# A change to a kernel

A Trainium2 kernel in raw Bass. Each change is traced through the code before it is run; then its result is given, and at the end why.

## The inputs

The reference program's inputs, by name, type and shape:

~~~text
x: float32 [128, 64, 128]
ctx_1024: float32 [128, 64, 128]
mask_1x1xSxS2_ik0: int32 [1, 1, 64, 64]
L0_attn_Wq: float32 [128, 128]
L0_attn_Wk: float32 [128, 128]
L0_attn_Wv: float32 [128, 128]
L0_attn_Wo: float32 [128, 128]
L0_xattn_Wq: float32 [128, 128]
L0_xattn_bq: float32 [128]
L0_xattn_Wk: float32 [128, 128]
L0_xattn_bk: float32 [128]
L0_xattn_Wv: float32 [128, 128]
L0_xattn_bv: float32 [128]
L0_xattn_Wo: float32 [128, 128]
L0_xattn_bo: float32 [128]
L0_ffn_gate_W: float32 [8, 128]
L0_ffn_gate_b: float32 [8]
L0_ffn_wi_W: float32 [512, 128]
L0_ffn_wi_b: float32 [512]
L0_ffn_wo_W: float32 [128, 512]
L0_ffn_wo_b: float32 [128]
L0_ffn_lora_A: float32 [8, 4, 128]
L0_ffn_lora_B: float32 [8, 512, 4]
L1_attn_Wq: float32 [128, 128]
L1_attn_bq: float32 [128]
L1_attn_Wk: float32 [128, 32]
L1_attn_bk: float32 [32]
L1_attn_Wv: float32 [128, 32]
L1_attn_bv: float32 [32]
L1_attn_Wc: float32 [32, 64]
L1_attn_We: float32 [64, 32]
L1_attn_Wo: float32 [128, 128]
L1_attn_bo: float32 [128]
L1_attn_gamma: float32 [128]
L1_attn_beta: float32 [128]
L1_xattn_Wq: float32 [128, 128]
L1_xattn_Wkv: float32 [256, 128]
L1_xattn_Wout: float32 [128, 128]
L1_xattn_lna_g: float32 [128]
L1_xattn_lna_b: float32 [128]
L1_xattn_lnb_g: float32 [8]
L1_xattn_lnb_b: float32 [8]
L1_xattn_Wqh: float32 [8, 8]
L1_xattn_bqh: float32 [8]
L1_xattn_Wkh: float32 [8, 8]
L1_xattn_bkh: float32 [8]
L1_xattn_Wvh: float32 [8, 8]
L1_xattn_bvh: float32 [8]
L1_xattn_theta: float32 []
L1_xattn_threshold: float32 []
L1_xattn_factor: float32 []
L1_xattn_temp: float32 []
L1_ffn_cn_w1: float32 [128, 128]
L1_ffn_cn_b1: float32 [128]
L1_ffn_cn_w2: float32 [128, 64]
L1_ffn_cn_b2: float32 [64]
L1_ffn_cn_w3: float32 [64, 32]
L1_ffn_cn_b3: float32 [32]
L1_ffn_cn_w4: float32 [32, 1]
L1_ffn_cn_b4: float32 [1]
L1_ffn_gc_w1: float32 [128, 64]
L1_ffn_gc_b1: float32 [64]
L1_ffn_gc_w2: float32 [64, 32]
L1_ffn_gc_b2: float32 [32]
L1_ffn_gc_w3: float32 [32, 1]
L1_ffn_gc_b3: float32 [1]
L1_ffn_adaptive_range: float32 [1]
L2_attn_m1_in_w: float32 [512, 128]
L2_attn_m1_conv_w: float32 [256, 4]
L2_attn_m1_conv_b: float32 [256]
L2_attn_m1_xproj_w: float32 [40, 256]
L2_attn_m1_dt_w: float32 [256, 8]
L2_attn_m1_dt_b: float32 [256]
L2_attn_m1_Alog: float32 [256, 16]
L2_attn_m1_D: float32 [256]
L2_attn_m1_out_w: float32 [128, 256]
L2_attn_m2_in_w: float32 [512, 128]
L2_attn_m2_conv_w: float32 [256, 4]
L2_attn_m2_conv_b: float32 [256]
L2_attn_m2_xproj_w: float32 [40, 256]
L2_attn_m2_dt_w: float32 [256, 8]
L2_attn_m2_dt_b: float32 [256]
L2_attn_m2_Alog: float32 [256, 16]
L2_attn_m2_D: float32 [256]
L2_attn_m2_out_w: float32 [128, 256]
L2_attn_norm_g: float32 [128]
L2_attn_norm_b: float32 [128]
L2_attn_ffn_g: float32 [128]
L2_attn_ffn_b: float32 [128]
L2_attn_ff1_w: float32 [512, 128]
L2_attn_ff1_b: float32 [512]
L2_attn_ff2_w: float32 [128, 512]
L2_attn_ff2_b: float32 [128]
L2_xattn_Wq: float32 [128, 512]
L2_xattn_Wk: float32 [128, 512]
L2_xattn_Wv: float32 [128, 512]
L2_xattn_Wo: float32 [512, 128]
L2_xattn_bo: float32 [128]
L2_ffn_w_router: float32 [128]
L2_ffn_W_qkv: float32 [384, 128]
L2_ffn_W_out: float32 [128, 128]
L2_ffn_g1: float32 [128]
L2_ffn_g2: float32 [128]
L2_ffn_W1: float32 [341, 128]
L2_ffn_W2: float32 [341, 128]
L2_ffn_W3: float32 [128, 341]
L3_attn_W_qkv: float32 [128, 4096]
L3_attn_W_out: float32 [2048, 128]
L3_xattn_wq_w: float32 [128, 128]
L3_xattn_wq_b: float32 [128]
L3_xattn_wk_w: float32 [128, 128]
L3_xattn_wk_b: float32 [128]
L3_xattn_wv_w: float32 [128, 128]
L3_xattn_wv_b: float32 [128]
L3_xattn_out_w: float32 [128, 128]
L3_xattn_out_b: float32 [128]
L3_ffn_router_w: float32 [128, 8]
L3_ffn_w1: float32 [8, 128, 256]
L3_ffn_w2: float32 [8, 256, 128]
~~~

## The kernel

This version passes the check below. Parts that the changes do not touch are left out, as marked.

~~~python
import math
from contextlib import ExitStack
import numpy as np
import concourse.bass as bass
from concourse import mybir
from concourse.alu_op_type import AluOpType as ALU
F32 = mybir.dt.float32
BF16 = mybir.dt.bfloat16
I32 = mybir.dt.int32
ACT = mybir.ActivationFunctionType
AX = mybir.AxisListType.X
P = 128
D = 128
S = 64
TPG = 4
GT = TPG * P
SPG = GT // S
BIG = 1e30
class Core:
    def __init__(self, nc, ctx, groups):
# ... lines 21 to 33 left out
        self.ident = sb("ident", [P, P])
        self.ones = sb("ones", [P, P])
class Weights:
# ... lines 37 to 40 left out
        C.ahead[name] = self
    def start(self, sp):
        for to, of in self.loads:
            sp.dma_start(to, of).then_inc(self.loaded, 16)
# ... lines 45 to 69 left out
def fill_wait(C, bank, times):
    for _ in range(times):
        C.nc.tensor.matmul(bank[:, 0:P], C.ident[:], C.ident[:], start=True, stop=True)
def load_x(C, x, constants):
    nc = C.nc
    with ExitStack() as ctx:
# ... lines 76 to 83 left out
        def _(sp):
# ... lines 85 to 87 left out
            sp.dma_start(C.ident[:], constants["ident"]).then_inc(loaded, 16)
# ... lines 89 to 111 left out
    def __init__(self, C, sc, eps, second=None):
        self.C, self.eps, self.second = C, eps, second
        self.shifted, self.rooted = sc.sem("shifted_var"), sc.sem("rooted_var")
    def dve(self, dve):
        C, nc = self.C, self.C.nc
# ... lines 117 to 143 left out
        self.C, self.eps, self.mean_square = C, eps, mean_square
        self.shifted, self.rooted = sc.sem("shifted_var"), sc.sem("rooted_var")
    def dve(self, dve):
        C, nc = self.C, self.C.nc
# ... lines 148 to 167 left out
NH, HD = 16, 8
NB = NH // 2
RG, HR = 4, 4
UT = 2
UPG = TPG // UT
VW = HD + 1
HV = NB * HD
WHOLE, ODD_HEADS = slice(0, HR), slice(1, HR, 2)
TABLE_TERMS = dict(
    rope=[(g, 0, WHOLE) for g in range(RG)] + [(g, n, ODD_HEADS) for n in (1, 2) for g in range(RG)],
    ctx=[(2 * pair + e, n, WHOLE) for pair in range(RG // 2) for n in range(3) for e in range(2)],
    mask=[(g, 0, WHOLE) for g in range(RG)])
def attn16_table(C, name, mode, W, kT_dram=None):
# ... lines 181 to 184 left out
    USEQ = UT * 2
# ... lines 186 to 188 left out
    with ExitStack() as ctx:
# ... lines 190 to 194 left out
        hmask = sb("hmask", [P, HR])
# ... lines 196 to 211 left out
        kbd = sb("kbd", [P, USEQ, HR, S])
        vbd = sb("vbd", [P, 2, USEQ, NB, 2, VW])
        s1, mx = sb("s1", [P, 2, RG, UT * HR, S]), sb("mx", [P, RG, UT * HR])
# ... lines 215 to 217 left out
        ps_s, ps_t = ps("ps_s", [P, RG, UT * HR * S]), ps("ps_t", [P, 2, 4 * P])
# ... lines 219 to 221 left out
        t_out, t_in, t_on = ps_t[:, 0, 0:UC], ps_t[:, 1, 0:UC], ps_t[:, 1, UC:2 * UC]
        t_rank = ps_t[:, 0, UC:2 * UC]
# ... lines 224 to 256 left out
        def _(sp):
            for to, of in loads:
                sp.dma_start(to[:], of).then_inc(loaded, 16)
# ... lines 260 to 265 left out
            for to, of in late:
                sp.dma_start(to[:], of).then_inc(late_loaded, 16)
# ... lines 268 to 276 left out
        def _(pe):
            def turn_rows(w):
                pe.wait_ge(xn_ready, w + 1)
                for t in range(UT):
                    last = nc.tensor.transpose(t_in[:, t * P:(t + 1) * P], xn[:, t, :], C.ident[:])
# ... lines 282 to 308 left out
            def rank_rows(w, par, first=False):
# ... lines 310 to 312 left out
                for t in range(UT):
                    last = nc.tensor.transpose(t_rank[:, t * P:(t + 1) * P], bc(s_own[:, par, t:t + 1], [P, P]), C.ident[:])
                last.then_inc(rank_done, 1)
            def scores(w, par):
                if rank:
                    pe.wait_ge(hidden_ready, w + 1)
                    for g in range(RG):
                        nc.tensor.matmul(ps_s[:, g, :], identb[:], bc(hidden[:, par, :, :].unsqueeze(2), [P, UT, HR, S]),
                                         start=True, stop=False, skip_group_check=True)
                else:
                    for g, n, heads in terms:
                        half = slice(S * (g % 2), S * (g % 2) + S)
                        to = ps_s[:, g, :].rearrange("p (t h k) -> p t h k", t=UT, k=S)[:, :, heads, :]
                        of = parts[half, n, HR * g:HR * g + HR, :][:, heads, :]
                        nc.tensor.matmul(to, repb[half, :], bc(of.unsqueeze(1), [S, UT, len(range(HR)[heads]), S]),
                                         start=n == 0, stop=False, skip_group_check=True)
                pe.wait_ge(kbd_ready, w + 1)
                pe.wait_ge(q_ready, w + 1)
                for t in range(UT):
                    for b in range(2):
                        q = 2 * t + b
                        for g in range(RG):
                            r = slice(32 * g, 32 * g + 32)
                            last = nc.tensor.matmul(ps_s[S * b:S * b + S, g, t * HR * S:(t + 1) * HR * S],
                                                    qT[r, par, q * S:(q + 1) * S], kbd[r, q, :, :], start=False, stop=True,
                                                    skip_group_check=True)
                last.then_inc(scores_done, 1)
            def turn_probs(par, m):
                for t in range(4):
                    g, h = (m % 2) * 2 + t // 2, (m // 2) * HR + 2 * (t % 2)
                    last = nc.tensor.transpose(ps_t[:, m % 2, t * P:(t + 1) * P],
                                               s1[:, par, g, h:h + 2, :].rearrange("p h k -> p (h k)"), C.ident[:])
                last.then_inc(pT_done, 1)
            def weigh_values(w, par):
# ... lines 347 to 349 left out
                for m in range(2 * UT):
                    for t in range(4):
                        n = (m % 2) * 4 + t
                        for b in range(2):
                            last = nc.tensor.matmul(
                                o_acc[S * b:S * b + S, m // 2, 2 * n:2 * n + 2, :].rearrange("p h v -> p (h v)"),
                                pT[:, m, t, S * b:S * b + S],
                                vbd[:, par, 2 * (m // 2) + b, n, :, :].rearrange("p e v -> p (e v)"), start=True, stop=True)
                last.then_inc(pv_done, 1)
            def turn_output(w):
                pe.wait_ge(on_ready, w + 1)
                for t in range(UT):
                    last = nc.tensor.transpose(t_on[:, t * P:(t + 1) * P], on[:, t, :], C.ident[:])
# ... lines 363 to 434 left out
        def _(act):
# ... lines 436 to 443 left out
            def rows_copy(w, par):
                act.wait_ge(xT_done, w + 1)
                nc.scalar.activation(xnT[:, par, :], t_in, ACT.Copy).then_inc(xT_ready, 1)
            def key_copy(w, first=False):
                if not rope:
# ... lines 449 to 453 left out
                    else:
                        last = nc.scalar.activation(kf[:], ps_b[:, 0:UC], ACT.Copy)
                    last.then_inc(k_read, 1)
            def query_copy(w, par):
                if not rope:
                    act.wait_ge(q_done, w + 1)
                    if cross:
                        last = nc.scalar.activation(qT[:, par, :], ps_a[:, 0:UC], ACT.Identity,
                                                    scale=1.0 if mask else HD ** -0.5, bias=bq[:, 0:1])
                    else:
                        last = nc.scalar.activation(qT[:, par, :], ps_a[:, 0:UC], ACT.Copy)
# ... lines 465 to 468 left out
            def output_copy(w):
# ... lines 470 to 472 left out
                else:
                    last = nc.scalar.activation(oT[:], tiles(t_on), ACT.Copy)
                last.then_inc(oT_ready, 1)
            def probs_copy(w, m):
                act.wait_ge(pT_done, w * 4 + (m + 1))
                nc.scalar.activation(pT[:, m, :, :], ps_t[:, m % 2, :].rearrange("p (t q) -> p t q", q=P),
                                     ACT.Copy).then_inc(pT_ready, 1)
# ... lines 480 to 519 left out
        def _(pool):
            nc.gpsimd.memset(vbd[:], 0.0)
            pool.drain()
            for e in range(2):
                last = nc.gpsimd.memset(vbd[S * e:S * e + S, :, :, :, e, HD:VW], 1.0)
# ... lines 525 to 531 left out
            def diagonal_keys(w):
                pool.wait_ge(kf_ready, w + 1)
                nc.gpsimd.tensor_tensor(kbd[:], bc(seqs(kf[:]).unsqueeze(2), [P, USEQ, HR, S]),
                                        bc(hmask[:].unsqueeze(1).unsqueeze(3), [P, USEQ, HR, S]), ALU.mult).then_inc(kbd_ready, 1)
# ... lines 536 to 593 left out
        def _(dve):
# ... lines 595 to 598 left out
            if rope:
                for w, r in ((wq, wqr), (wk, wkr)):
                    pairs, turned = w[:].rearrange("p (n e) -> p n e", e=2), r[:].rearrange("p (n e) -> p n e", e=2)
                    ts(turned[:, :, 0], pairs[:, :, 1], -1.0, None, ALU.mult)
                    nc.vector.tensor_copy(turned[:, :, 1], pairs[:, :, 0])
                ts(cosq[:], cosT[:], HD ** -0.5, None, ALU.mult)
                ts(sinq[:], sinT[:], HD ** -0.5, None, ALU.mult)
            if cross:
                ts(bq[:], bq[:], 1.0 if mask else HD ** -0.5, None, ALU.mult)
            if rank:
                for w in (wk, wv):
                    ts(w[:], w[:], g1[:, 0:1], None, ALU.mult)
                ts(wq[:], wq[:], g1[:, 0:1], HD ** -0.5, ALU.mult, ALU.mult)
                nc.vector.tensor_copy(identb[:], C.ident[:])
# ... lines 613 to 616 left out
            def prepare_table():
# ... lines 618 to 627 left out
                for x in range(2):
                    tt(repb[:, S * x:S * x + S], C.ident[:, 0:S], C.ident[:, S:2 * S], ALU.add)
# ... lines 630 to 637 left out
            def shift(w, par):
                dve.wait_ge(scores_done, w + 1)
                heads = ps_s[:].rearrange("p g (x k) -> p g x k", k=S)
                nc.vector.tensor_reduce(mx[:], heads, AX, ALU.max)
                dve.drain()
                tt(s1[:, par, :, :, :], heads, bc(mx[:].unsqueeze(3), [P, RG, UT * HR, S]), ALU.subtract).then_inc(shifted, 1)
            def normalise(w):
                dve.wait_ge(pv_done, w + 1)
                nc.vector.reciprocal(rden[:], o_acc[:, :, :, HD])
                dve.drain()
                tt(on[:].rearrange("p t (h e) -> p t h e", e=HD), o_acc[:, :, :, 0:HD],
                   bc(rden[:].unsqueeze(3), [P, UT, NH, HD]), ALU.mult).then_inc(on_ready, 1)
            def diagonal_values(w, par):
                dve.wait_ge(v_done, w + 1)
                for e in range(2):
                    r = slice(S * e, S * e + S)
                    last = nc.vector.tensor_copy(vbd[r, par, :, :, e, 0:HD],
# ... lines 655 to 740 left out
def linear_shapes(W):
    return dict(wq=[P, D], wo=[P, D], we=[S, D], wkT=[32, P], wvT=[32, P], wcT=[S, 32], bq=[P, 1], bk32=[32, 1], bv32=[32, 1],
                bo=[P, D], gamma=[P, D], beta=[P, D], hmask=[P, HR], triu=[P, S])
# ... lines 744 to 748 left out
def attn16_linear(C, name, W):
    nc = C.nc
    UC = UT * P
    USEQ = UT * 2
    NP = HR // 2
    last_unit = C.NG * UPG - 1
    with ExitStack() as ctx:
# ... lines 756 to 760 left out
        bo, hmask, triu = sb("bo", [P, D]), sb("hmask", [P, HR]), sb("triu", [P, S])
        both, bv32w = sb("both", [32, D]), sb("bv32w", [32, P])
# ... lines 763 to 765 left out
        qbd = sb("qbd", [P, 2, USEQ, HR, S])
        vbd = sb("vbd", [P, 2, USEQ, NB, 2, VW])
        s1 = sb("s1", [P, 2, RG, USEQ * NP, S])
# ... lines 769 to 773 left out
        ps_s, ps_a, ps_b = ps("ps_s", [P, RG, 512]), ps("ps_a", [P, 2, UC]), ps("ps_b", [P, 512])
        ps_c, ps_t = ps("ps_c", [P, 512]), ps("ps_t", [P, 512])
# ... lines 776 to 778 left out
        t_in, t_on = ps_a[:, 0, :], ps_t[:, 0:UC]
# ... lines 780 to 798 left out
        def _(pe):
# ... lines 800 to 809 left out
            def turn_rows(w, par, first=False):
# ... lines 811 to 813 left out
                for t in range(UT):
                    last = nc.tensor.transpose(t_in[:, t * P:(t + 1) * P], xn[:, par, t, :], C.ident[:])
# ... lines 816 to 828 left out
            def scores(w, par):
                pe.wait_ge(qbd_ready, w + 1)
                for s in range(USEQ):
                    for e in range(2):
                        for g in range(RG):
# ... lines 834 to 839 left out
            def weigh_values(w, par):
                pe.wait_ge(masked, w + 1)
                pe.wait_ge(vbd_ready, w + 1)
                for t in range(UT):
                    for n in range(NB):
                        for b in range(2):
                            s = 2 * t + b
                            last = nc.tensor.matmul(o_acc[S * b:S * b + S, t, 2 * n:2 * n + 2, :].rearrange("p h v -> p (h v)"),
                                                    s1[:, par, n // NP, s * NP + n % NP, :],
                                                    vbd[:, par, s, n, :, :].rearrange("p e v -> p (e v)"), start=True, stop=True)
                last.then_inc(pv_done, 1)
            def turn_output(w):
                pe.wait_ge(on_ready, w + 1)
                for t in range(UT):
                    last = nc.tensor.transpose(t_on[:, t * P:(t + 1) * P], on[:, t, :], C.ident[:])
# ... lines 855 to 901 left out
        def _(act):
# ... lines 903 to 912 left out
            def rows_copy(w, par):
                act.wait_ge(xT_done, w + 1)
                nc.scalar.activation(xnT[:, par, :], t_in, ACT.Copy).then_inc(xT_ready, 1)
# ... lines 916 to 923 left out
            def output_copy(w):
                act.wait_ge(oT_done, w + 1)
                nc.scalar.activation(oT[:], tiles(t_on), ACT.Copy).then_inc(oT_ready, 1)
# ... lines 927 to 964 left out
        def _(pool):
            nc.gpsimd.memset(vbd[:], 0.0)
            pool.drain()
            for e in range(2):
                last = nc.gpsimd.memset(vbd[S * e:S * e + S, :, :, :, e, HD:VW], 1.0)
# ... lines 970 to 977 left out
            def join_features(w, par, first=False):
# ... lines 979 to 984 left out
                nc.gpsimd.tensor_tensor(qbd[:, par, :, :, :], bc(seqs(feat[:, par, 0, :]).unsqueeze(2), [P, USEQ, HR, S]),
                                        bc(hmask[:].unsqueeze(1).unsqueeze(3), [P, USEQ, HR, S]),
# ... lines 987 to 1004 left out
        def _(dve):
# ... lines 1006 to 1020 left out
            def mask(w, par):
                dve.wait_ge(scores_done, w + 1)
                tt(s1[:, par, :, :, :], ps_s[:].rearrange("p g (x q) -> p g x q", q=S),
                   bc(triu[:].unsqueeze(1).unsqueeze(1), [P, RG, USEQ * NP, S]), ALU.mult).then_inc(masked, 1)
            def diagonal_values(w, par):
                dve.wait_ge(v_done, w + 1)
                for e in range(2):
# ... lines 1028 to 1030 left out
                    last = tt(vbd[r, par, :, :, e, 0:HD], own, bc(bias.unsqueeze(1), [S, USEQ, NB, HD]), ALU.add)
                last.then_inc(vbd_ready, 1)
            def normalise(w):
                dve.wait_ge(pv_done, w + 1)
                ts(rden[:], o_acc[:, :, :, HD], 1e-6, None, ALU.add)
# ... lines 1036 to 1038 left out
                tt(on[:].rearrange("p t (h e) -> p t h e", e=HD), o_acc[:, :, :, 0:HD],
                   bc(rden[:].unsqueeze(3), [P, UT, NH, HD]), ALU.mult).then_inc(on_ready, 1)
# ... lines 1041 to 1108 left out
class Front:
    def __init__(self, C, sc, bank, src, scale, shift):
        self.C, self.nc, self.bank, self.src, self.scale, self.shift = C, C.nc, bank, src, scale, shift
# ... lines 1112 to 1124 left out
    def pe(self, pe, j):
        pe.wait_ge(self.xn_ready, j + 1)
        for p in range(TPG):
            last = self.nc.tensor.transpose(self.bank[:, p * P:(p + 1) * P], self.xn[:, p, :], self.C.ident[:])
        last.then_inc(self.xT_done, 1)
    def act(self, act, j):
        act.wait_ge(self.xT_done, j + 1)
        self.nc.scalar.activation(self.xnT[:], self.bank[:], ACT.Copy).then_inc(self.xT_ready, 1)
# ... lines 1133 to 1143 left out
def gated_ffn(C, name, W):
# ... lines 1145 to 1148 left out
    with ExitStack() as ctx:
# ... lines 1150 to 1164 left out
        def _(sp):
            for to, of in ((w1[:], W["w1"]), (w2[:], W["w2"]), (g[:], W["g"])):
                sp.dma_start(to, of).then_inc(loaded, 16)
# ... lines 1168 to 1241 left out
def lora_ffn(C, name, W):
# ... lines 1243 to 1247 left out
    with ExitStack() as ctx:
# ... lines 1249 to 1281 left out
        def _(pe):
            pe.wait_ge(loaded, n_loaded)
            def turn_rows(j):
                pe.wait_ge(xn_ready, j + 1)
                for p in range(TPG):
                    last = nc.tensor.transpose(ps_j[:, p * P:(p + 1) * P], xn[:, p, :], C.ident[:])
# ... lines 1288 to 1293 left out
            def outputs(i):
                pe.wait_ge(out_read, i + 1)
                for c in range(NF):
# ... lines 1297 to 1299 left out
                    for p in range(TPG):
                        last = nc.tensor.matmul(ps_o[:, p * D:(p + 1) * D], hid[:, c, p * P:(p + 1) * P], wo[:, c, :],
                                                start=c == 0 and p == 0, stop=c == NF - 1, skip_group_check=True)
# ... lines 1303 to 1307 left out
            with pe.Fori(0, C.NG // 2) as i2:
                for h in range(2):
# ... lines 1310 to 1313 left out
                    for p in range(TPG):
                        last = nc.tensor.transpose(ps_l[:, p * P:(p + 1) * P], low[:, p, :, :].rearrange("p c r -> p (c r)"),
                                                   C.ident[:])
# ... lines 1317 to 1326 left out
        def _(act):
            scales.act(act)
            act.wait_ge(loaded, n_loaded)
            def turned(j, h):
                act.wait_ge(xT_done, j + 1)
                nc.scalar.activation(xnT[:, h, :], ps_j[:], ACT.Copy).then_inc(xT_ready, 1)
            turned(0, 0)
            with act.Fori(0, C.NG // 2) as i2:
                for h in range(2):
                    i = i2 * 2 + h
                    act.wait_ge(lowT_done, i + 1)
                    nc.scalar.activation(lowT[:], ps_l[:], ACT.Copy).then_inc(lowT_ready, 1)
                    turned(i + 1, 1 - h)
# ... lines 1340 to 1524 left out
def attn64(C, name, W, groups_of_heads, q_per_kv, kT_dram=None):
# ... lines 1526 to 1540 left out
    with ExitStack() as ctx:
# ... lines 1542 to 1556 left out
        ps_s, ps_t, ps_o = ps("ps_s", [P, 2, GT]), ps("ps_t", [P, UT, GT]), ps("ps_o", [P, UT, GT])
        ps_out, ps_j = ps("ps_out", [P, TPG, D]), ps("ps_j", [P, GT])
        spare = [ps_j[:], ps_o[:, 0, :], ps_o[:, 1, :], ps_t[:, 0, :], ps_t[:, 1, :]]
        bank = [ps_j[:]] + [ps_o[:, n, :] for n in range(MID - 1)] + [ps_j[:]] + [ps_t[:, n, :] for n in range(MID - 1)]
# ... lines 1561 to 1601 left out
        def _(pe):
# ... lines 1603 to 1627 left out
            def turn_rows(g):
                pe.wait_ge(xn_ready, g + 1)
                for p in range(TPG):
                    last = nc.tensor.transpose(ps_j[:, p * P:(p + 1) * P], xn[:, p, :], C.ident[:])
# ... lines 1632 to 1644 left out
            def turn_probs(x, par):
                pe.wait_ge(probs, x + 1)
                for t in range(UT):
                    for j in range(NJ):
                        last = nc.tensor.transpose(ps_t[:, t, j * P:(j + 1) * P],
                                                   s1[:, par, t, 2 * j:2 * j + 2, :].rearrange("p a k -> p (a k)"), C.ident[:])
# ... lines 1651 to 1667 left out
            def project_output(x, u, hg):
                pe.wait_ge(oT_ready, x + 1)
                for t in range(UT):
                    for j in range(NJ):
                        last = nc.tensor.matmul(ps_out[:, UT * u + t, :], oT[:, t, j, :], wo[:, t, hg * NJ + j, :],
                                                start=hg == 0 and u == 0 and t == 0 and j == 0, stop=False, skip_group_check=True)
# ... lines 1674 to 1747 left out
        def take(eng, copy, scaled, kind, n, par, of):
            if kind == "q":
                return scaled(qT[:, par, n, :], of)
            if kind == "k":
                return copy(kT[:, par, n, :], of)
            return copy(val[:, par, n * VSEQ:(n + 1) * VSEQ, :, :].rearrange("p s k d -> p (s k d)"), of)
# ... lines 1754 to 1763 left out
        def _(act):
            scales.act(act, ACT.Exp)
            act_copy = lambda to, of: nc.scalar.activation(to, of, ACT.Copy)
            act_scaled = lambda to, of: nc.scalar.activation(to, of, ACT.Copy, scale=HW ** -0.5)
# ... lines 1768 to 1774 left out
            def rows_copy(g, gpar):
                act.wait_ge(xT_done, g + 1)
                nc.scalar.activation(xnT[:, gpar, :], ps_j[:], ACT.Copy).then_inc(xT_ready, 1)
            def probs_copy(x):
                act.wait_ge(pT_done, x + 1)
                nc.scalar.activation(pT[:].rearrange("p t j q -> p t (j q)"), ps_t[:], ACT.Copy).then_inc(pT_ready, 1)
# ... lines 1781 to 1783 left out
            def output_copy(x):
                act.wait_ge(oT_done, x + 1)
                nc.scalar.activation(oT[:].rearrange("p t j q -> p t (j q)"), ps_o[:], ACT.Copy).then_inc(oT_ready, 1)
# ... lines 1787 to 1832 left out
        def _(dve):
            scales.dve(dve)
            dve_copy = nc.vector.tensor_copy
            dve_scaled = lambda to, of: nc.vector.tensor_scalar(to, of, HW ** -0.5, None, ALU.mult)
# ... lines 1837 to 1907 left out
def coupled_ffn(C, name, W):
# ... lines 1909 to 1915 left out
    with ExitStack() as ctx:
# ... lines 1917 to 1930 left out
        bank = ps("bank", [P, NSET, 2, GT])
# ... lines 1932 to 1951 left out
        def _(pe):
# ... lines 1953 to 1955 left out
            nc.tensor.matmul(sums, C.ones[:], nm_pick[:].rearrange("p n b -> p (n b)"), start=True, stop=False, skip_group_check=True)
            for n in range(C.NT):
                last = nc.tensor.matmul(sums[:, 2 * n:2 * n + 2], C.X[:, n, :], rs_pick[:, n, :], start=False, stop=True,
                                        skip_group_check=True)
            last.then_inc(g_done, 1)
            def global_layer(n, to, w, of):
                pe.wait_ge(g_act, n)
                nc.tensor.matmul(to, w, of, start=True, stop=True).then_inc(g_done, 1)
            def enter(j, q):
# ... lines 1965 to 1967 left out
                for p in range(PT):
                    last = nc.tensor.transpose(bank[:, q, p // TPG, p % TPG * P:(p % TPG + 1) * P], xn[:, j % 2, p, :], C.ident[:])
# ... lines 1970 to 2000 left out
            def leave(q, r):
                pe.wait_ge(updated[q], (r + 1) * CYCLES)
                for p in range(PT):
                    last = nc.tensor.transpose(bank[:, q, p // TPG, p % TPG * P:(p % TPG + 1) * P], cur[:, q, p * P:(p + 1) * P],
                                               C.ident[:])
# ... lines 2006 to 2031 left out
        def _(act):
# ... lines 2033 to 2035 left out
            def enter(q, r):
                act.wait_ge(xT_done[q], r + 1)
                nc.scalar.activation(cur[:, q, :], bank[:, q, :, :].rearrange("p e n -> p (e n)"), ACT.Copy).then_inc(cur_ready[q], 1)
# ... lines 2039 to 2051 left out
            nc.scalar.activation(mean[:], bank[:, NSET - 1, 0, 0:NSEQ], ACT.Copy).then_inc(g_act, 1)
# ... lines 2053 to 2139 left out
def mamba(C, name, W, BC_rows, part_rows):
# ... lines 2141 to 2148 left out
    with ExitStack() as ctx:
# ... lines 2150 to 2174 left out
        bank = (ps_j, ps_k)
# ... lines 2176 to 2196 left out
        both = [P, NHF, GT]
        @block.sync
        def _(sp):
# ... lines 2200 to 2234 left out
            with sp.Fori(*LOOPS[0]) as pair:
                for par in range(2):
                    group(pair * 2 + par, par)
            for par in range(2):
                group(SECOND - 2 + par, par, True)
            with sp.Fori(*LOOPS[1]) as pair:
                for par in range(2):
                    group(pair * 2 + par, par)
# ... lines 2243 to 2246 left out
        def _(pool):
# ... lines 2248 to 2294 left out
            with pool.Fori(0, C.NG - 1) as pair:
                for par in range(2):
                    group(pair * 2 + par, par)
# ... lines 2298 to 2301 left out
        def _(pe):
            pe.wait_ge(loaded, n_loaded)
            pe.wait_ge(prepared, n_prepared)
            def turn(j, second):
                pe.wait_ge(xn_ready, j + 1)
                for p in range(TPG):
                    to = ps_j[:, p * P:(p + 1) * P]
                    if not second:
                        last = nc.tensor.transpose(to, xn[:, p, :], C.ident[:])
# ... lines 2311 to 2357 left out
            def add(of, s):
                for m in range(NHF):
                    last = nc.tensor.matmul(ps_y[:, m, :], C.ident[:], of[:, m, :], start=s == 0, stop=s == NS - 1)
# ... lines 2361 to 2390 left out
            def group(i, par, of, fronts=AHEAD):
                for s in range(AHEAD, NS):
                    front(i + 1, s, 1 - par, True, of[1], of[2])
                    if s == SKIPPED:
                        skip(par, of[0])
                    step(i, s, par)
                for s in range(AHEAD):
                    if s < fronts:
                        front(i + 2, s, par, True, of[2], of[3])
                    step(i + 1, s, 1 - par, (lambda: project(i, of[0])) if s == 0 else None)
# ... lines 2401 to 2410 left out
            with pe.Fori(*LOOPS[0]) as pair:
                for par in range(2):
                    group(pair * 2 + par, par, [0, 0, 0, 0])
            for par in range(2):
                group(SECOND - 2 + par, par, [int(par + n >= 2) for n in range(4)])
            with pe.Fori(*LOOPS[1]) as pair:
                for par in range(2):
                    group(pair * 2 + par, par, [1, 1, 1, 1])
# ... lines 2419 to 2425 left out
        def _(act):
# ... lines 2427 to 2469 left out
            def front(j, s, par, in_loop, second, next_second):
# ... lines 2471 to 2477 left out
                elif s == 5:
# ... lines 2479 to 2481 left out
                    nc.scalar.activation(low[0:64, :], ps_k[0:64, :], ACT.Copy).then_inc(rows_low, 1)
# ... lines 2483 to 2507 left out
            def group(i, par, of):
                for s in range(AHEAD, NS):
                    state(i, s, par, of[0])
                    front(i + 1, s, 1 - par, True, of[1], of[2])
                if not of[0]:
                    first_norm(i)
                act.wait_ge(dt_ready, i + 2)
                state(i + 1, 0, 1 - par, of[1])
                front(i + 2, 0, par, True, of[2], of[3])
                for s in range(1, AHEAD):
                    state(i + 1, s, 1 - par, of[1])
# ... lines 2519 to 2532 left out
            with act.Fori(*LOOPS[0]) as pair:
                for par in range(2):
                    group(pair * 2 + par, par, [0, 0, 0, 0])
            for par in range(2):
                group(SECOND - 2 + par, par, [int(par + n >= 2) for n in range(4)])
            with act.Fori(*LOOPS[1]) as pair:
                for par in range(2):
                    group(pair * 2 + par, par, [1, 1, 1, 1])
# ... lines 2541 to 2544 left out
        def _(dve):
# ... lines 2546 to 2552 left out
            def diagonals(second):
                for m in range(NHF):
                    last = nc.vector.tensor_scalar(diagD[:, m, :], C.ident[:], Dp[:, second, m:m + 1], None, ALU.mult)
# ... lines 2556 to 2635 left out
            with dve.Fori(*LOOPS[0]) as pair:
                for par in range(2):
                    group(pair * 2 + par, par, False)
            for par in range(2):
                group(SECOND - 2 + par, par, False, True)
            with dve.Fori(*LOOPS[1]) as pair:
                for par in range(2):
                    group(pair * 2 + par, par, True)
# ... lines 2644 to 2765 left out
PAIRS = HD // 2
# ... lines 2767 to 2773 left out
def focus_shapes(W):
# ... lines 2775 to 2778 left out
    shapes.update(hmask=[P, HR], wk_rows=[P, 2, 32], vmask=[P, 32], even=[P, 8, GT], pT=[P, RG, GT])
# ... lines 2780 to 2787 left out
def focus_block(C, name, W):
    nc = C.nc
    with ExitStack() as ctx:
# ... lines 2791 to 2804 left out
        hmask, g_km, be_km = col("hmask", HR), col("g_km", HR), col("be_km", HR)
# ... lines 2806 to 2818 left out
        vals = sb("vals", [P, 8, GT])
# ... lines 2820 to 2822 left out
        qs, kbd = sb("qs", [P, GT]), sb("kbd", [P, GT // 32, HR, 32])
        s1, pT = sb("s1", [P, 2, RG, GT]), sb("pT", [P, RG, GT])
        mx = sb("mx", [P, RG, 4 * HR])
        vbd, rden = sb("vbd", [P, GT // 32, RG, HR, HD]), sb("rden", [P, GT])
# ... lines 2827 to 2831 left out
        roped = [kbd[:].rearrange("p a b c -> p (a b c)").rearrange("p (n t) -> p n t", n=4), got[1][:, 0:4, :], vals[:, 4:8, :]]
        ps_s, ps_t, ps_a = ps("ps_s", [P, RG, GT]), ps("ps_t", [P, 2, GT]), ps("ps_a", [P, 2, GT])
# ... lines 2834 to 2878 left out
        def _(pe):
# ... lines 2880 to 2885 left out
            def rope_inputs(e, h, ks, v_bank):
                for n, (plain, turned) in enumerate((("q", turned_q), ("k", turned_k))):
# ... lines 2888 to 2890 left out
                    nc.tensor.matmul(ps_s[:, 2 * n + 1, :], turned[:], h, start=True, stop=True).then_inc(e_done, 1)
                if v_bank is not None:
                    nc.tensor.matmul(v_bank, weights["v"][:], h, start=True, stop=True).then_inc(e_v_done, 1)
            def enter_rows(c):
# ... lines 2895 to 2898 left out
                for t in range(4):
                    last = nc.tensor.transpose(ps_t[:, c % 2, t * P:(t + 1) * P], rows_n[s][:, (c % FCHUNKS) * 4 + t, :],
                                               C.ident[:])
# ... lines 2902 to 2914 left out
            def project(ph, n):
                j, it, ch = job(ph, n)
# ... lines 2917 to 2919 left out
                elif ph["first"]:
                    pe.wait_ge(e_cur, 16 + ch * 2 + 2)
                    pe.wait_ge(e_vals, 8 + ch + 1)
                else:
                    pe.wait_ge(e_cur, 2 * ch + 2)
                    pe.wait_ge(e_vals, ch + 1)
                nc.tensor.matmul(ps_a[:, 0, :], centred_q[:], cur[ch], start=True, stop=True)
                nc.tensor.matmul(ps_a[:, 1, :], centred_k[:], keys[ch], start=True, stop=True).then_inc(qk_done, 1)
            def carry(ph, n):
                j, it, ch = job(ph, n)
                pe.wait_ge(qk_taken, j + 1)
                if it < ITERS - 1:
                    nc.tensor.matmul(ps_a[:, 0, :], weights["kh"][:], keys[ch], start=True, stop=True)
                nc.tensor.matmul(ps_a[:, 1, :], weights["vh"][:], vals[:, ch, :], start=True, stop=True).then_inc(kv_done, 1)
            def variances(ph, n):
                j, _, _ = job(ph, n)
                pe.wait_ge(squared, j + 1)
                for m in range(2):
                    last = nc.tensor.matmul(ps_a[:, m, :], mean8[:], square[:, m, :], start=True, stop=True)
                last.then_inc(var_done, 1)
            def masks(ph, n):
                j, _, _ = job(ph, n)
                if n:
                    pe.wait_ge(scores_read, j)
                for r in range(RG):
                    w = slice(32 * r, 32 * r + FCHUNKS)
                    nc.tensor.matmul(ps_s[:, r, :], short_q[w, :], bc(short_k[w, ph["place"], :].unsqueeze(1), [4, 16, 32]),
                                     start=True, stop=False, skip_group_check=True)
            def scores(ph, n):
                j, _, _ = job(ph, n)
                pe.wait_ge(qk_ready, j + 1)
                for t in range(4):
                    for g in range(4):
                        pair = 4 * t + g
                        for r in range(RG):
                            rr = slice(32 * r, 32 * r + 32)
# ... lines 2956 to 2971 stand in the diff
                if r == 0:
                    pe.wait_ge(exped, 2 * j + 2)
                    pe.wait_ge(v_taken, 2 * j + 2)
                elif r == 1 and j:
                    pe.wait_ge(den_read, j)
                elif r >= 2:
                    pe.wait_ge(pT_ready, 4 * j + r - 1)
                for t in range(4):
                    last = nc.tensor.transpose(ps_t[:, r % 2, t * P:(t + 1) * P], s1[:, j % 2, r, t * P:(t + 1) * P], C.ident[:])
                last.then_inc(pT_done, 1)
            def weigh(ph, n):
                j, _, _ = job(ph, n)
                pe.wait_ge(pT_ready, 4 * j + 4)
                for t in range(4):
                    for g in range(4):
                        q = slice(t * P + 32 * g, t * P + 32 * g + 32)
                        for r in range(RG):
                            rr = slice(32 * r, 32 * r + 32)
                            nc.tensor.matmul(ps_t[rr, 0, q], vbd[:, 4 * t + g, r, :, :].rearrange("p h d -> p (h d)"), pT[:, r, q], start=True, stop=True,
                                             skip_group_check=True)
                for r in range(RG):
                    rr = slice(32 * r, 32 * r + 32)
                    last = nc.tensor.matmul(ps_t[rr, 1, :], vmask[:], pT[:, r, :], start=True, stop=True)
                last.then_inc(out_done, 1)
            def run(ph):
# ... lines 2997 to 3001 left out
                for n in range(2):
                    if n:
                        pe.wait_ge(var_read, first + n)
                    project(ph, n)
                    carry(ph, n)
                    pe.wait_ge(kv_taken, first + n + 1)
                    variances(ph, n)
                masks(ph, 0)
                for t in range(N + 1):
                    j = first + t
                    if t + 2 < N:
                        pe.wait_ge(var_read, j + 2)
                        project(ph, t + 2)
                    if t < N:
                        scores(ph, t)
                    if t:
                        for r in range(RG):
                            turn_probs(ph, t - 1, r)
                    if t + 2 < N:
                        carry(ph, t + 2)
                    if t:
                        weigh(ph, t - 1)
                    if t + 2 < N:
                        pe.wait_ge(kv_taken, j + 3)
                        variances(ph, t + 2)
# ... lines 3027 to 3033 stand in the diff
                cols = slice(0, 2 * ph["chunks"])
                nc.tensor.matmul(ps_a[:, 0, cols], C.ones[:], sums[:].rearrange("p c w -> p (c w)")[:, cols], start=True,
                                 stop=True).then_inc(summed, 1)
            run(PHASES[0])
            ORDER = [(c // 2) + (c % 2) * FCHUNKS for c in range(8)]
            def centre_y(i):
                c = ORDER[i]
                if i == 0:
                    pe.wait_ge(l_chosen, 1)
                else:
                    pe.wait_ge(l_chosen, i + 1)
                if i >= 2:
                    pe.wait_ge(l_scaled, i - 1)
                nc.tensor.matmul(ps_t[:, i % 2, :], centre_row[:], got[0][:, c, :], start=True, stop=True).then_inc(l_centred, 1)
            def variance_y(i):
                pe.wait_ge(l_square, i + 1)
                if i >= 2:
                    pe.wait_ge(l_spread, i - 1)
                nc.tensor.matmul(ps_a[:, i % 2, :], mean_row[:], square[:, i % 2, :], start=True, stop=True).then_inc(l_var, 1)
            def products_y(i):
                pe.wait_ge(l_hat, i + 1)
                pe.wait_ge(l_spread, min(8, i + 1))
                if i >= 2:
                    pe.wait_ge(e_read, 16 + i - 1)
                if i % 2 == 0:
                    rope_inputs(i, hat[i % 2], "q", None)
                else:
                    rope_inputs(i, hat[i % 2], "k", None)
                    pe.wait_ge(l_scaled, i + 1)
                    nc.tensor.matmul(ps_t[:, 1, :], weights["v"][:], hat[i % 2], start=True, stop=True).then_inc(e_v_done, 1)
            centre_y(0)
            variance_y(0)
            for i in range(8):
                if i + 1 < 8:
                    if (i + 1) % 2 == 1 and i + 1 >= 3:
                        pe.wait_ge(e_vals, 8 + (i + 1) // 2)
                    centre_y(i + 1)
                    variance_y(i + 1)
                products_y(i)
            pe.wait_ge(e_vals, 12)
            pe.wait_ge(e_read, 24)
            run(PHASES[1])
            for c in range(FCHUNKS):
                pe.wait_ge(y_ready, c + 1)
                if c >= 2:
                    pe.wait_ge(y_read, c - 1)
                for t in range(4):
# ... lines 3081 to 3086 stand in the diff
                for b in range(2):
                    at = (2 * r + b) * FT
                    act.dma_start(xr[at:at + FT, :, :], C.X[S * b:S * b + FT, r:C.NT:4, :]).then_inc(rows_in, 16)
            act.wait_ge(loaded, n_loaded)
            act.wait_ge(asked, 1)
            nc.scalar.activation(trig[:].rearrange("p a n t -> p (a n t)"), trig[:].rearrange("p a n t -> p (a n t)"),
                                 ACT.Sin).then_inc(answered, 1)
            act.wait_ge(asked, 2)
            nc.scalar.activation(scale[:], scale[:], ACT.Sqrt).then_inc(answered, 1)
            nc.scalar.preload_act_table_set("natural_log_exp_and_others")
            def inverse_root(to, of, bias):
                nc.scalar.activation(to, of, ACT.Ln, bias=bias)
                act.drain()
                return nc.scalar.activation(to, to, ACT.Exp, scale=-0.5)
            for n, s in enumerate((1, 0)):
                act.wait_ge(row_shift, n + 1)
                inverse_root(rs[:, s, :], rs[:, s, :], 0.0).then_inc(row_scale, 1)
            for s in range(2):
                act.wait_ge(row_shift, 4)
                src = xr[:] if s == 0 else raw_b
                for m in range(FTILES):
                    last = nc.scalar.activation(rows_n[s][:, m, :], src[:, m, :], ACT.Identity, scale=rs[:, s, m:m + 1],
                                                bias=nm[:, s, m:m + 1])
                    if m % 4 == 3:
                        last.then_inc(rows_normed, 1)
            def enter_hat(c):
# ... lines 3113 to 3115 left out
                nc.scalar.activation(hat[c % 2], ps_t[:, c % 2, :], ACT.Identity, scale=lna_g[:, 0:1],
                                     bias=lna_b[:, 0:1]).then_inc(e_hat, 1)
            def enter_values(c):
                act.wait_ge(e_v_done, c + 1)
                nc.scalar.activation(vals[:, c, :], ps_a[:, c % 2, :], ACT.Copy).then_inc(e_vals, 1)
# ... lines 3121 to 3132 left out
            def take_kv(ph, n):
                j, it, ch = job(ph, n)
                act.wait_ge(kv_done, j + 1)
                if it < ITERS - 1:
                    nc.scalar.activation(keys[ch], ps_a[:, 0, :], ACT.Identity, bias=b_k[:, 0:1])
                nc.scalar.activation(vals[:, ch, :], ps_a[:, 1, :], ACT.Identity, bias=b_v[:, 0:1]).then_inc(kv_taken, 1)
            def spreads(ph, n):
                j, _, _ = job(ph, n)
                act.wait_ge(var_done, j + 1)
                if j:
                    act.wait_ge(normed, j)
                nc.scalar.activation(spread[:], ps_a[:], ACT.Ln, bias=eps[:, 0:1]).then_inc(var_read, 1)
            def inverse_spreads():
                act.drain()
                nc.scalar.activation(spread[:], spread[:], ACT.Exp, scale=-0.5).then_inc(spread_ready, 1)
            def exponents(ph, n, half):
                j, _, _ = job(ph, n)
                if half == 0:
                    act.wait_ge(scores_read, j + 1)
                at = s1[:, j % 2, 2 * half:2 * half + 2, :]
                nc.scalar.activation(at, at, ACT.Exp).then_inc(exped, 1)
            def take_probs(ph, n):
                j, _, _ = job(ph, n)
                if j:
                    act.wait_ge(out_done, j)
                for r in range(RG):
                    act.wait_ge(pT_done, 4 * j + r + 1)
                    nc.scalar.activation(pT[:, r, :], ps_t[:, r % 2, :], ACT.Copy).then_inc(pT_ready, 1)
# ... lines 3161 to 3169 stand in the diff
                act.wait_ge(out_done, j + 1)
                if j:
                    act.wait_ge(got_ready, j)
                nc.scalar.activation(rden[:], ps_t[:, 1, :], ACT.Ln).then_inc(den_read, 1)
                act.drain()
                nc.scalar.activation(rden[:], rden[:], ACT.Exp, scale=-1.0).then_inc(rden_ready, 1)
            def run(ph):
                N = jobs(ph)
                for n in range(2):
                    take_qk(ph, n)
                    take_kv(ph, n)
                    spreads(ph, n)
                    inverse_spreads()
                for t in range(N + 1):
                    if t + 2 < N:
                        take_qk(ph, t + 2)
                    if t:
                        take_probs(ph, t - 1)
                    if t + 2 < N:
                        take_kv(ph, t + 2)
                    if t < N:
                        exponents(ph, t, 0)
                    if t:
                        denominators(ph, t - 1)
# ... lines 3194 to 3200 left out
            def square_y(i):
# ... lines 3202 to 3204 left out
                nc.scalar.activation(square[:, i % 2, :], ps_t[:, i % 2, :], ACT.Square).then_inc(l_square, 1)
# ... lines 3206 to 3212 left out
            def values_y(i):
                if i % 2:
                    act.wait_ge(e_v_done, 8 + (i + 1) // 2)
                    nc.scalar.activation(vals[:, i // 2, :], ps_t[:, 1, :], ACT.Copy).then_inc(e_vals, 1)
# ... lines 3217 to 3231 left out
        def _(pool):
            nc.gpsimd.memset(vbd[:], 0.0).then_inc(prepared, 1)
# ... lines 3234 to 3256 left out
            def update(ph, n):
                j, it, ch = job(ph, n)
# ... lines 3259 to 3262 left out
                nc.gpsimd.tensor_tensor(cur[ch], cur[ch], got[it][:, ch, :], ALU.add).then_inc(cur_added, 1)
                if it == 1:
# ... lines 3265 to 3268 left out
                    nc.gpsimd.tensor_tensor(change[x % 2], got[1][:, ch, :], got[0][:, ch, :], ALU.subtract).then_inc(changed, 1)
# ... lines 3270 to 3286 left out
        def _(dve):
# ... lines 3288 to 3338 left out
            for w, r in ((weights["q"], turned_q), (weights["k"], turned_k)):
                pairs, turned = w[:].rearrange("p (n e) -> p n e", e=2), r[:].rearrange("p (n e) -> p n e", e=2)
                ts(turned[:, :, 0], pairs[:, :, 1], -1.0, None, ALU.mult)
                nc.vector.tensor_copy(turned[:, :, 1], pairs[:, :, 0])
# ... lines 3343 to 3350 left out
            ts(scale[:], scale[:], HD ** -0.5, None, ALU.mult)
# ... lines 3352 to 3363 left out
            for c in range(8):
                if c >= 2:
                    dve.wait_ge(e_cur, 2 * c - 2)
                rope(0, 2 * c + 1, c % 2, 0, 0)
                rope(0, 2 * c + 2, c % 2, 2, 2)
            def scale_queries(ph, n):
                j, _, _ = job(ph, n)
                dve.wait_ge(normed, j + 1)
                ts(qs[:], qk[:, j % 3, 0, :], g_q[:, 0:1], be_q[:, 0:1], ALU.mult, ALU.add)
            def spread_heads(ph, n):
                j, _, _ = job(ph, n)
                for h in range(HR):
                    last = ts(kbd[:, :, h, :], qk[:, j % 3, 1, :].rearrange("p (s k) -> p s k", k=32), g_km[:, h:h + 1],
                              be_km[:, h:h + 1], ALU.mult, ALU.add)
                last.then_inc(qk_ready, 1)
            def shift(ph, n):
                j, _, _ = job(ph, n)
                dve.wait_ge(scores_done, j + 1)
                wide = lambda t: t.rearrange("p r (x k) -> p r x k", k=32)
                nc.vector.tensor_reduce(mx[:], wide(ps_s[:]), AX, ALU.max)
                dve.drain()
                if j >= 2:
                    dve.wait_ge(pT_done, 4 * j - 4)
                tt(wide(s1[:, j % 2, :, :]), wide(ps_s[:]), bc(mx[:].unsqueeze(3), [P, RG, 4 * HR, 32]),
                   ALU.subtract).then_inc(scores_read, 1)
# ... lines 3389 to 3397 stand in the diff
                dve.wait_ge(rden_ready, j + 1)
                if it == 2:
                    dve.wait_ge(changed, changes(ph, jobs(ph)))
                tt(got[it % 2][:, ch, :], ps_t[:, 0, :], rden[:], ALU.mult).then_inc(got_ready, 1)
            def distance(ph, n):
                j, it, ch = job(ph, n)
                if it != 1:
                    return
                x = changes(ph, n)
                dve.wait_ge(changed, x + 1)
                last = nc.vector.tensor_reduce(sums[:, ch, :], change[x % 2].rearrange("p (s w t) -> p w s t", w=2, t=FW),
                                               mybir.AxisListType.XY, ALU.add, apply_absolute_value=True)
                last.then_inc(change_read, 1)
            def run(ph):
                N = jobs(ph)
                scale_queries(ph, 0)
                spread_heads(ph, 0)
                for t in range(N + 1):
                    if t < N:
                        shift(ph, t)
                    if t + 1 < N:
                        scale_queries(ph, t + 1)
                        spread_heads(ph, t + 1)
                    if t:
                        result(ph, t - 1)
# ... lines 3423 to 3426 left out
            def choose(ph):
# ... lines 3428 to 3431 left out
                if f:
                    nc.vector.tensor_reduce(totals[:, 0, 0:1], src, AX, ALU.add)
                    dve.drain()
                    wide, n, count = totals[:, 0, 0:1], kept[:, 0, 0:1], P * NH * S * HD
                else:
                    nc.vector.tensor_reduce(totals[:], src.rearrange("p (s c w) -> p s w c", s=2, w=2), AX, ALU.add)
                    dve.drain()
                    wide, n, count = totals[:].rearrange("p s w -> p (s w)"), kept[:].rearrange("p s w -> p (s w)"), P * NH * FW * HD
# ... lines 3440 to 3457 left out
            def normal_y(i):
# ... lines 3459 to 3463 left out
                tt(hat[i % 2], ps_t[:, i % 2, :], spread[:, i % 2, :], ALU.mult).then_inc(l_scaled, 1)
# ... lines 3465 to 3483 left out
            for c in range(FCHUNKS):
                dve.wait_ge(y_done, c + 1)
                tiles = xr[:, 4 * c:4 * c + 4, :]
                tt(tiles, tiles, ps_t[:, c % 2, :].rearrange("p (t d) -> p t d", d=D), ALU.add).then_inc(y_read, 1)
# ... lines 3488 to 3495 left out
def constants():
    c = {"ident": np.eye(P, dtype=np.float32)}
# ... lines 3498 to 3502 left out
    c["hmask"] = (row[:, None] // HD % HR == np.arange(HR)[None, :]).astype(np.float32)
    inv = (1.0 / 10000.0 ** (np.arange(0, HD, 2, dtype=np.float32) / HD)).astype(np.float32)
# ... lines 3505 to 3525 left out
    for to, of, sign in ((0, 2, 1), (1, 3, -1), (2, 0, -1), (3, 1, 1)):
        perm[of * 32 + quarter, to * 32 + quarter] = sign
# ... lines 3528 to 3536 left out
    c["base"] = base[np.arange(P) % HD // 2].reshape(P, 1)
    head = np.kron(np.eye(NH), np.ones((HD, HD)))
    c["centre"] = (np.eye(P) - head / HD).astype(np.float32)
    c["mean8"] = (head / HD).astype(np.float32)
    c["centre_row"] = (np.eye(P) - np.ones((P, P)) / P).astype(np.float32)
    c["mean_row"] = np.full((P, P), 1.0 / P, np.float32)
    c["vmask"] = (row[:, None] // 32 == np.arange(P)[None, :] // HD % HR).astype(np.float32)
# ... lines 3544 to 3550 left out
def layouts(v):
# ... lines 3552 to 3566 left out
    a["a1_We"] = np.ascontiguousarray(np.repeat(v["L1_attn_We"].reshape(S, 4, 1, HD), NH // 4, axis=2).reshape(S, D))
# ... lines 3568 to 3632 left out
    for k in ("qh", "kh", "vh"):
        blocks_ = np.zeros((NH, HD, NH, HD), np.float32)
# ... lines 3635 to 3638 left out
        a["x1_b_" + k] = np.ascontiguousarray(np.tile(v["L1_xattn_b" + k].reshape(HD, 1), (NH, 1)))
    a["x1_lna_g"], a["x1_lna_b"] = col("L1_xattn_lna_g"), col("L1_xattn_lna_b")
    a["x1_lnb_g"], a["x1_lnb_b"] = (np.ascontiguousarray(np.tile(v["L1_xattn_lnb_" + k].reshape(HD, 1), (NH, 1)))
# ... lines 3642 to 3650 left out
    C.following = name
# ... lines 3652 to 3712 left out
        C = Core(nc, ctx, groups)
# ... lines 3714 to 3741 left out
~~~

## The check

Each version is built for the chip and then run in the instruction-level simulator with its race detector on. The run must end, and the outputs must be finite and agree with the reference within bounds. A version can fail by a data race, a semaphore race, a deadlock, NaN or inf, wrong values, a read of memory that it has not written, or a refusal by the build. The simulator fills memory that was never written with NaN and refuses most reads of bytes that still belong to an earlier tile. The race detector takes semaphore waits and drains, with what follows from them, as order. Queue order serves between TensorE's matmuls and transposes, except in the row-tile case below; on another engine it does not order a compute instruction's write after an earlier compute instruction's read, whatever the distance. It also counts as data races, when nothing orders them, two engines on one PSUM bank and 32-partition quadrant, reads included; two matmuls from different row tiles of one tiling mode into one bank and quadrant; and two Pool instructions in which different Q7 cores both read or both write the same 16 partitions, the cores being counted from each operand's start partition. A wait on an engine's compute instruction covers its earlier compute instructions. Most reads of SBUF or PSUM bytes last written under another tensor's name are refused, padding included.

## Change 1, to the kernel above

~~~diff
--- before.py
+++ after.py
@@ -2956,16 +2956,12 @@
                             last = nc.tensor.matmul(ps_s[32 * g:32 * g + 32, r, t * P:(t + 1) * P], qs[rr, 32 * pair:32 * pair + 32],
                                                     kbd[rr, pair, :, :], start=False, stop=True, skip_group_check=True)
                 last.then_inc(scores_done, 1)
-            def spread_values(ph, n):
+            def turn_values(ph, n):
                 j, _, ch = job(ph, n)
                 pe.wait_ge(kv_taken, j + 1)
                 pe.wait_ge(got_ready, j)
-                for pair in range(GT // 32):
-                    for h in range(HR):
-                        last = nc.tensor.matmul(ps_t[32 * h:32 * h + 32, 0, 32 * pair:32 * pair + 32],
-                                                vals[:, ch, 32 * pair:32 * pair + 32],
-                                                C.ident[:].rearrange("p (g h d) -> p g h d", g=RG, h=HR)[:, :, h, :],
-                                                start=True, stop=True, skip_group_check=True)
+                for t in range(4):
+                    last = nc.tensor.transpose(ps_t[:, 0, t * P:(t + 1) * P], vals[:, ch, t * P:(t + 1) * P], C.ident[:])
                 last.then_inc(v_done, 1)
             def turn_probs(ph, n, r):
                 j, _, _ = job(ph, n)
@@ -3027,7 +3023,7 @@
                     if t + 1 < N:
                         masks(ph, t + 1)
                     if t < N:
-                        spread_values(ph, t)
+                        turn_values(ph, t)
                 pe.wait_ge(den_read, first + N)
                 pe.wait_ge(got_ready, first + N)
                 pe.wait_ge(sums_in, 2 if first else 1)
@@ -3081,6 +3077,9 @@
                     last = nc.tensor.matmul(ps_t[:, c % 2, t * P:(t + 1) * P], got[0][:, c, t * P:(t + 1) * P], weights["out"][:],
                                             start=True, stop=True)
                 last.then_inc(y_done, 1)
+        def value_blocks(heads):
+            turned = ps_t[:, 0, :].rearrange("p (t g h d) -> p t g h d", t=4, g=RG, h=HR)
+            return [(vbd[32 * h:32 * h + 32, b:GT // 32:4, :, h, :], turned[32 * b:32 * b + 32, :, :, h, :]) for h in heads for b in range(4)]
         @block.scalar
         def _(act):
             for r in range(2, 4):
@@ -3161,9 +3160,8 @@
             def take_values(ph, n):
                 j, _, _ = job(ph, n)
                 act.wait_ge(v_done, j + 1)
-                for h in (2, 3):
-                    last = nc.scalar.activation(vbd[32 * h:32 * h + 32, :, :, h, :],
-                                                ps_t[32 * h:32 * h + 32, 0, :].rearrange("p (s g d) -> p s g d", g=RG, d=HD), ACT.Copy)
+                for to, of in value_blocks((3,)):
+                    last = nc.scalar.activation(to, of, ACT.Copy)
                 last.then_inc(v_taken, 1)
             def denominators(ph, n):
                 j, _, _ = job(ph, n)
@@ -3389,9 +3387,8 @@
             def take_values(ph, n):
                 j, _, _ = job(ph, n)
                 dve.wait_ge(v_done, j + 1)
-                for h in (0, 1):
-                    last = nc.vector.tensor_copy(vbd[32 * h:32 * h + 32, :, :, h, :],
-                                                 ps_t[32 * h:32 * h + 32, 0, :].rearrange("p (s g d) -> p s g d", g=RG, d=HD))
+                for to, of in value_blocks((0, 1, 2)):
+                    last = nc.vector.tensor_copy(to, of)
                 last.then_inc(v_taken, 1)
             def result(ph, n):
                 j, it, ch = job(ph, n)
~~~

### Trace

1. The diff, hunk by hunk.
 - Hunk 1: `spread_values` becomes `turn_values`. The 64 matmuls into `ps_t[32h.., 0, ..]` become four 128x128 transposes into `ps_t[:, 0, :]`; `v_done` is kept.
 - Hunk 2: the call in `run` on the tensor queue is renamed.
 - Hunk 3: new helper `value_blocks(heads)`, giving pairs of `vbd` destination and `ps_t` bank-0 source.
 - Hunk 4: `take_values` on the scalar engine goes from heads 2 and 3 to head 3, now four copies.
 - Hunk 5: `take_values` on the vector engine goes from heads 0 and 1 to heads 0, 1 and 2, now twelve copies.

2. Hunk 1, values. Before, the matmul for (pair, h) put token 32·pair+k on partition 32h+k, with columns 32·pair + 8g + d. Now `nc.tensor.transpose(ps_t[:, 0, t * P:(t + 1) * P], vals[:, ch, t * P:(t + 1) * P], C.ident[:])` puts token 128t+p on partition p and feature f at column 128t+f. For t=0 the columns are 0..127 and for t=3 they are 384..511, so all 512 fp32 columns of one bank are written. Operands are fp32 in SBUF and the output is PSUM, which is legal.

3. Hunk 1, order on the bank. Does a transpose overwrite something still being read? `pe.wait_ge(got_ready, j)` covers `result` of job j-1, which reads `ps_t[:, 0, :]`. Before it, `weigh(j-1)` waited `pT_ready >= 4(j-1)+4`, so the four `take_probs` copies had left the bank. At j=0 the wait is for 0; what used the bank earlier lies partly in omitted lines, but the write footprint is the same bank and all four quadrants as before. `pe.wait_ge(kv_taken, j + 1)` covers the write of `vals[:, ch, :]`. The contraction spans all 128 rows, so no different row tiles are mixed by these transposes. Closed.

4. Hunk 3, shapes. `turned` splits 512 as t=4, g=4, h=4, d=8. `turned[32b:32b+32, :, :, h, :]` is [32, 4, 4, 8]. `vbd` is [P, 16, 4, 4, 8], and `b:GT // 32:4` selects b, b+4, b+8, b+12, so the destination is [32, 4, 4, 8] with steps 512, 32 and 1. Three free dims fit the 4-D layout the Trainium skill gives for an operand. Partitions come from dim 0 alone on both sides.

5. Hunk 3, meaning. Source partition 32b+k at t is token 128t+32b+k, which belongs to pair 4t+b at row k. The destination row is 32h+k at pair index b+4t. For h=3, b=1, t=2 the pair is 9, the token is 288+k, and the destination is `vbd[96+k, 9, g, 3, d]`. That is the value formerly stored there. Does `weigh` agree? It reads `vbd[:, 4 * t + g, r, :, :]`, unchanged. The layout is right.

6. Do input and output in different quadrants break a copy, for instance source partitions 0..31 and destination 96..127? These copies have one tensor input, in PSUM. The Vector hang condition on the skill page needs an instruction with two SBUF tensor inputs in different quadrants. None of the twelve is such an instruction, and all starts are multiples of 32. Closed.

7. Hunks 4 and 5, counts. Each engine increments `v_taken` once, on its last copy. After job j the total is 2j+2, as `pe.wait_ge(v_taken, 2 * j + 2)` expects: 2 at j=0, 8 at j=3. A wait on the last copy covers the earlier ones, so the count holds.

8. `vbd` writes. The scalar engine writes rows 96..127, the vector engine rows 0..95, so the two never meet in SBUF. Is the previous reader finished? `v_done` for job j follows `got_ready >= j`, which follows `rden_ready`, which follows `out_done` of job j-1, after all matmuls of `weigh(j-1)`. The diagonal pattern h = row quadrant is kept, so the zeros of Pool's memset stay off the diagonal.

9. Hunks 4 and 5, reads of PSUM. Which quadrants of bank 0 does each engine read? Before, the scalar engine read partitions 64..127 and the vector engine 0..63, because the source was `ps_t[32 * h:32 * h + 32, 0, :]`: disjoint quadrants. Now `for h in heads for b in range(4)` makes each engine walk all four source quadrants.
 - Scalar, heads (3,): b=0, 1, 2, 3 reads partitions 0, 32, 64, 96, columns 128t+32g+24+d.
 - Vector, heads (0, 1, 2): for each h, the same b=0..3 and the same starts.
 The columns differ by h, but the bank and the quadrants coincide. The Trainium skill on PSUM states that two engines on the same bank and 32-partition quadrant collide, reads against reads included and disjoint columns included. The check counts it as a data race.

10. Does anything order the two sets of reads? The scalar side prints `act.wait_ge(v_done, j + 1)` followed directly by its four copies. The vector side prints `dve.wait_ge(v_done, j + 1)` followed directly by its twelve. Both are released by the same increment, from the last transpose. Trip j=0: `v_done` reaches 1, and both may start on partitions 0..31 of bank 0. Trip j=1: `v_done` reaches 2, same picture. The last job repeats it.

11. Could an earlier wait on one engine imply the other's copies are over? The copies raise only `v_taken`, at the end; its printed waiter is the tensor queue in `turn_probs`, which comes after both. For the vector engine to come second, it would have to wait, before its own copies of job j, on something that shows the scalar engine's copies of job j to be over. Neither printed `take_values` contains such a wait. The callers' remaining lines (3194 to 3200 and 3423 to 3426) are left out, so the exact place of the calls is not visible. The old disjoint-quadrant reads did not require cross-engine order, and no printed line supplies one. The suspicion of step 9 therefore stands.

12. Remaining places. The rename in `run` matches the definition. `value_blocks` is defined before both engines' functions and reads `ps_t` and `vbd`, both in scope. `vals` and `C.ident` are the operands read before the change. No buffer grows.

13. Weighing. Values, shapes, counts and the reuse of `vbd` hold up. The fault is that the scalar and vector engines now read the same bank and the same four quadrants with only a common `v_done` before them. It appears at the first job, before any output is compared. The unseen caller lines leave a small chance of accidental order. Forecast: a data race, as a PSUM bank conflict between the two `take_values`.

Verdict before the run: it fails with a data race (chance of passing: 4 in 100).

### Result

The version failed with a data race.

~~~text
PsumBankConflict: PSUM bank conflict (core 0): Activation READ(x1_ps_t) and the earlier DVE READ(x1_ps_t) both use PSUM bank 4, partitions 0-31, and nothing orders them: the earlier instruction is DVE instruction #2274 and engine Activation is only synchronized with DVE instructions through #2260.
Prior Instruction I-12757 : DVE TensorCopy out=[dt.float32@x1_vbd_set+131088:[[2048, 32], [512, 4], [32, 4], [1, 8]]] in=[dt.float32@x1_ps_t_set+16:[[1024, 32], [32, 16], [1, 8]]] 
Current Instruction I-10831 : ACT Activation wait:S[x1_v_done]>=1 out=[dt.float32@x1_vbd_set+196632:[[2048, 32], [512, 4], [32, 4], [1, 8]]] in=[dt.float32@x1_ps_t_set+24:[[1024, 32], [32, 16], [1, 8]], 0, 1, 0] func=ActivationFunctionType.Copy 
~~~

## Trying a fix

Steps 9 to 11 found this: DVE #2274 is head 2's copy (`+16`), Activation's is head 3's (`+24`), both on bank 4, partitions 0-31, Activation synchronized only through #2260. Activation needs the vector copies finished; `v_taken >= 2 * j + 1` supplies that.

~~~diff
--- before.py
+++ after.py
@@ -3161,4 +3161,5 @@
                 j, _, _ = job(ph, n)
                 act.wait_ge(v_done, j + 1)
+                act.wait_ge(v_taken, 2 * j + 1)
                 for to, of in value_blocks((3,)):
                     last = nc.scalar.activation(to, of, ACT.Copy)
~~~

Earlier jobs leave `v_taken` at 2j, and the scalar engine cannot raise it while it waits, so 2j+1 means that all twelve vector copies are over. `turn_probs` still waits for 2j+2 before the next job, so counts and semaphore order hold. The risk is a deadlock if left-out caller lines make the vector engine wait for later scalar work before its `take_values`; `v_done` already follows `result` of the previous job, so this is unlikely. Chance of passing: 88 in 100.

The patched version passed the check.

The run confirms that `v_taken >= 2 * j + 1` orders the scalar copies after the vector copies and that no deadlock follows; the patched version was not run on a chip. The patch cures the fault and keeps the transposes and the split by head. It gives up the overlap of the two `take_values`. Splitting `value_blocks` by source quadrant would need no order between the engines. The forecast's "unlikely" rested partly on left-out caller lines.

## Why change 1 failed

Two engines that read one PSUM bank and 32-partition quadrant need an order between them even where their columns differ; the check states this rule, and a common release by `v_done` is no such order. In the kernel before the change, the source rows `ps_t[32 * h:32 * h + 32, 0, :]` kept the engines in separate quadrants.

The Trainium skill's PSUM page says a chip raises `PSUM_COLLISION` when two engines' reads overlap there, with mostly wrong data for colliding reads; on a chip, not run.

The trace in hindsight. Step 9 decided it, by listing the source quadrants of each engine, and step 10 showed that only the common `v_done` releases both. Both hold. Step 11 left a doubt that rested on omitted caller lines; the message settles it, since it found nothing that orders the two reads. Step 3 also leaned partly on omitted lines for what used the bank before j=0. The pass of the patched version, which keeps `turn_values` and the `v_taken` counts, agrees with steps 5 and 7 on layout and counts.

To carry over. When a change moves data to other partitions or columns of a PSUM bank, and two engines share the evacuation of that bank, list again which 32-partition quadrants each engine reads: a split by columns needs an order between the engines, while a split by source quadrant does not.
